# A change to a kernel

A Trainium2 kernel in raw Bass. Each change is traced through the code before it is run; then its result is given, and at the end why.

## The inputs

From the reference program:

~~~python
kernel_name = 'mk_cond_resid_d4_seqx_r4_03d825'
~~~

The reference program's inputs, by name, type and shape:

~~~text
x: float32 [64, 64, 512]
itok_B_1_198: int32 [64]
itok_B_0_7: int32 [64]
itok_B_0_6: int32 [64]
itok_B_0_3: int32 [64]
L0_cond_weights: float32 [200, 64, 64]
L1_cond_weights: float32 [8, 64, 64]
L2_cond_W: float32 [512, 512]
L2_cond_A: float32 [8, 16, 512]
L2_cond_Bm: float32 [8, 512, 16]
L2_cond_scalings: float32 [8]
L3_cond_W_base: float32 [512, 512]
L3_cond_Wt: float32 [512, 512]
L3_cond_A: float32 [4, 16, 512]
L3_cond_B_w: float32 [4, 512, 16]
L3_cond_Wp: float32 [512, 512]
L3_cond_scaling: float32 [4]
~~~

## The kernel

This version passes the check below.

~~~python
from contextlib import ExitStack
import concourse.bass as bass
from concourse import mybir
F32 = mybir.dt.float32
F32R = mybir.dt.float32r
I32 = mybir.dt.int32
ALU = mybir.AluOpType
ACT = mybir.ActivationFunctionType
ET = mybir.EngineType
NP = 32
KC = 4
NX = 4
NS = 4
NTA = 4
NV = 8
NM = 4
NY = 4
NO = 3
NU = 2
WARM = 4
QB = 4
NQ = NP // QB
CL_POOL = (1, 3)
A3T, B2T, B3T, A2T = 0, 256, 768, 1024
WA_COLS = 1536
ID, MB, MK, SC2, SC3, I2 = 0, 128, 130, 134, 135, 136
CC_COLS = 200
VROWS = 576
RG = 4
def build(nc, xT, wa, cc, w2, wbt, wt, wpt, w0t, w1, ivec, ireg, out):
    vd = nc.dram_tensor("v_table", (2 * VROWS, 512), F32).ap()
    vdr = vd.rearrange("(h r) n -> r h n", h=2)
    with ExitStack() as ctx:
        def sb(name, shape, dt=F32):
            return ctx.enter_context(nc.sbuf_tensor(name, shape, dt))
        def sem(name):
            return ctx.enter_context(nc.semaphore(name))
        X = sb("X", [128, NX, 2, KC, 128])
        XS = sb("XS", [128, NS, KC, 256], F32R)
        FH = sb("FH", [128, KC, 512], F32R)
        FL = sb("FL", [128, KC, 512], F32R)
        TA2 = sb("TA2", [128, 8, 8, 16], F32R)
        TE = sb("TE", [128, 4, 8, 16], F32R)
        TAP = sb("TAP", [128, NTA, 8, 64], F32R)
        VP = sb("VP", [128, NV, 512], F32R)
        G3S = VP[:, :, :].rearrange("p (k h) n -> p k h n", h=2)
        W0G = sb("W0G", [128, 2 * QB, 64])
        BD0 = sb("BD0", [128, 2 * QB, 128])
        BD1 = sb("BD1", [128, 2 * QB, 128])
        W1I = sb("W1I", [128, 8, 64])
        MS = sb("MS", [128, NM, 2, 128], F32R)
        YS = sb("YS", [128, NY, 2, 512], F32R)
        W2S = YS
        OUT = sb("OUT", [128, NO, 2, 512])
        WPT = OUT[:, 0:2, :, :].rearrange("p a b n -> p (a b) n")
        B2S = sb("B2S", [128, KC, 2, 128], F32R)
        B3S = sb("B3S", [128, KC, 2, 64], F32R)
        CU = sb("CU", [128, NU, 256])
        DU = sb("DU", [128, NU, 256])
        UU = sb("UU", [128, NU, 128])
        US = sb("US", [128, NU, 2, 128], F32R)
        WA = sb("WA", [128, WA_COLS])
        CC = sb("CC", [128, CC_COLS])
        W2 = sb("W2", [128, KC, 512])
        G3 = sb("G3", [128, KC, 512])
        WT = sb("WT", [128, KC, 512])
        T = WT
        W1R = sb("W1R", [128, 8, 64])
        PT = sb("PT", [128, KC, 2, 64])
        PTS = sb("PTS", [128, KC, 2, 64], F32R)
        HB = sb("HB", [128, 128], F32R)
        BPM = sb("BPM", [128, 4, 128], F32R)
        T3 = sb("T3", [128, 2, 512])
        BC = T3[:, 0, :]
        V3T = sb("V3T", [128, 2, 512], F32R)
        V2U = sb("V2U", [128, 512])
        WPS = sb("WPS", [128, KC, 2, 512], F32R)
        VTS = WPS
        IV = sb("IV", [128, 98], I32)
        IX = sb("IX", [128, 64], I32)
        IR = sb("IR", [1, 192], I32)
        bank = {n: ctx.enter_context(nc.psum_tensor(n, [128, 512], F32))
                for n in ("Y0", "Y1", "Y2", "Z0", "Z1", "U0", "U1", "M")}
        FB = [bank[n] for n in ("Y0", "Y1", "Z0", "Z1")]
        V2B, PB, V3B, BPB = bank["Y2"], bank["U0"], bank["U1"], bank["M"]
        CB = [bank[n] for n in ("U0", "U1", "M", "Y2")]
        BASEB, BTB = bank["U0"], bank["U1"]
        LASTB = [bank[f"Y{(NP - 3) % 3}"], bank[f"Y{(NP - 2) % 3}"]]
        def yb(i):
            return bank[f"Y{i % 3}"]
        def zb(i):
            return bank[f"Z{i % 2}"]
        def ub(i):
            return bank[f"U{i % 2}"]
        def f32(ap):
            return ap.bitcast(F32)
        def wa_k(at, n, k):
            return WA[:, at + n * k:at + n * (k + 1)]
        def ta2(h):
            return TA2[:, :, :, :].rearrange("p a (k h) r -> p h k a r", h=2)[:, h]
        def te(h):
            return TE[:, :, :, :].rearrange("p e (k h) r -> p h k e r", h=2)[:, h]
        def columns(h):
            return slice(256 * h, 256 * h + 256)
        sc2, sc3 = CC[:, SC2:SC2 + 1], CC[:, SC3:SC3 + 1]
        a2v = WA[:, A2T:A2T + 512].rearrange("p (k a r) -> p k a r", k=KC, a=8)
        b2v = WA[:, B2T:B2T + 512].rearrange("p (k n) -> p k n", k=KC)
        b3v = WA[:, B3T:B3T + 256].rearrange("p (k n) -> p k n", k=KC)
        ptb = PB[:, 0:256].rearrange("p (k n) -> p k n", k=KC)
        btb = BTB[:, 0:256].rearrange("p (k e r) -> p k e r", k=KC, e=4)
        dma_ir, dma_iv, dma_cc, dma_wa, dma_a2t, dma_w1, dma_vt = (
            sem(f"dma_{n}") for n in ("ir", "iv", "cc", "wa", "a2t", "w1", "vt"))
        dma_w2 = [sem(f"dma_w2_{k}") for k in range(KC)]
        dma_wbt = [sem(f"dma_wbt_{k}") for k in range(KC)]
        dma_wt = [sem(f"dma_wt_{k}") for k in range(KC)]
        dma_wpt = [sem(f"dma_wpt_{k}") for k in range(KC)]
        dma_x = [sem(f"dma_x{s}") for s in range(NX)]
        dma_out = [sem(f"dma_out{s}") for s in range(NO)]
        dma_v = [sem(f"dma_v{s}") for s in range(NV)]
        dma_w0 = [sem(f"dma_w0_{s}") for s in range(2)]
        pe_warm, pe_p, pe_v3, pe_bp, pe_v2, pe_c, pe_base, pe_f, pe_bt = (
            sem(f"pe_{n}") for n in ("warm", "p", "v3", "bp", "v2", "c", "base", "f", "bt"))
        pe_m, pe_lr1, pe_main, pe_lr2, pe_left, pe_last = (
            sem(f"pe_{n}") for n in ("m", "lr1", "main", "lr2", "left", "last"))
        act_w2h, act_g3h, act_b2h, act_b3h, act_wph, act_pt, act_v3x, act_bph, act_v3h = (
            sem(f"act_{n}") for n in ("w2h", "g3h", "b2h", "b3h", "wph", "pt", "v3x", "bph", "v3h"))
        act_a2h, act_v2u, act_ch, act_bc, act_fh, act_bth = (
            sem(f"act_{n}") for n in ("a2h", "v2u", "ch", "bc", "fh", "bth"))
        act_xh, act_mh, act_cu, act_uh, act_yh, act_out, act_last = (
            sem(f"act_{n}") for n in ("xh", "mh", "cu", "uh", "yh", "out", "last"))
        dve_zero, dve_g2, dve_g3, dve_g3h, dve_w2l, dve_g3l, dve_b2l, dve_b3l, dve_ix = (
            sem(f"dve_{n}") for n in ("zero", "g2", "g3", "g3h", "w2l", "g3l", "b2l", "b3l", "ix"))
        dve_wpl, dve_ptl, dve_v3a, dve_bpl, dve_bpm, dve_v3l, dve_a2l, dve_t, dve_cl = (
            sem(f"dve_{n}") for n in ("wpl", "ptl", "v3a", "bpl", "bpm", "v3l", "a2l", "t", "cl"))
        dve_fl, dve_btl, dve_w1i = (sem(f"dve_{n}") for n in ("fl", "btl", "w1i"))
        dve_xl, dve_tap, dve_ml, dve_du, dve_uu, dve_ul, dve_yl, dve_out = (
            sem(f"dve_{n}") for n in ("xl", "tap", "ml", "du", "uu", "ul", "yl", "out"))
        pool_zero, pool_cl, pool_bd = (sem(f"pool_{n}") for n in ("zero", "cl", "bd"))
        def wait_cl(eng, e):
            if e in CL_POOL:
                eng.wait_ge(pool_cl, CL_POOL.index(e) + 1)
            else:
                eng.wait_ge(dve_cl, e + 1 - sum(j < e for j in CL_POOL))
        def wait_out_slot(eng, g):
            if g >= NO:
                eng.wait_ge(dma_out[g % NO], 16 * (g // NO))
        def table_rows(eng_t, off, count, most):
            return nc.values_load_multi_w_load_instructions(
                IR[0:1, off:off + count], engines=[eng_t], min_val=0, max_val=most,
                skip_runtime_bounds_check_because="rows of the adapter tables, by the reference")[1]
        block = ctx.enter_context(nc.Block())
        @block.sync
        def _(sp):
            def load_x(g):
                if g >= NX:
                    sp.wait_ge(dve_xl, 2 * (g - NX) + 2)
                sp.dma_start(X[:, g % NX, :, :, :], xT[g]).then_inc(dma_x[g % NX], 16)
            def load_w2(k):
                sp.dma_start(W2[:, k, :], w2[:, k, :]).then_inc(dma_w2[k], 16)
            def load_g3(k):
                sp.dma_start(G3[:, k, :], wbt[:, k, :]).then_inc(dma_wbt[k], 16)
            sp.dma_start(CC[:, :], cc).then_inc(dma_cc, 16)
            load_w2(0)
            load_w2(1)
            load_g3(1)
            sp.dma_start(WA[:, 0:A2T], wa[:, 0:A2T]).then_inc(dma_wa, 16)
            for k in range(KC):
                sp.dma_start(WT[:, k, :], wt[:, k, :]).then_inc(dma_wt[k], 16)
            for k in range(KC):
                sp.dma_start(WPT[:, k, :], wpt[:, k, :]).then_inc(dma_wpt[k], 16)
            for k in range(2, KC):
                load_g3(k)
                load_w2(k)
            sp.dma_start(WA[:, A2T:WA_COLS], wa[:, A2T:WA_COLS]).then_inc(dma_a2t, 16)
            load_x(0)
            for h in range(2):
                sp.dma_start(W1R[64 * h:64 * h + 64, :, :], w1).then_inc(dma_w1, 16)
            load_x(1)
            sp.wait_ge(dve_v3l, 1)
            sp.dma_start(vdr[512:576], f32(V3T[0:64, :, :])).then_inc(dma_vt, 16)
            for e in range(4):
                wait_cl(sp, e)
                sp.dma_start(vdr[128 * e:128 * e + 128], f32(VTS[:, e, :, :])).then_inc(dma_vt, 16)
            for g in range(2, NX):
                load_x(g)
            for g in range(NP // 2 - 2):
                if g + NX < NP // 2:
                    load_x(g + NX)
                sp.wait_ge(act_out, 2 * g + 2)
                sp.dma_start(out[256 * g:256 * g + 256, :].rearrange("(j p) n -> p j n", p=128),
                             OUT[:, g % NO, :, :]).then_inc(dma_out[g % NO], 16)
            for i in range(NP - 4, NP - 2):
                sp.wait_ge(act_out, i + 1)
                sp.dma_start(out[128 * i:128 * i + 128, :], OUT[:, (i // 2) % NO, i % 2, :]
                             ).then_inc(dma_out[(i // 2) % NO], 16)
            i, slot = NP - 2, (NP // 2 - 1) % NO
            sp.wait_ge(dve_out, 1)
            sp.dma_start(out[128 * i:128 * i + 128, :], OUT[:, slot, 0, :]).then_inc(dma_out[slot], 16)
            i = NP - 1
            for h in range(2):
                sp.wait_ge(act_last, h + 1)
                sp.dma_start(out[128 * i:128 * i + 128, columns(h)], OUT[:, slot, 1, columns(h)]
                             ).then_inc(dma_out[slot], 16)
            for s in range(NO):
                parts = [2 if g == NP // 2 - 2 else 3 if g == NP // 2 - 1 else 1 for g in range(s, NP // 2, NO)]
                sp.wait_ge(dma_out[s], 16 * sum(parts))
        @block.tensor
        def _(pe):
            pe.wait_ge(dve_zero, 1)
            z = UU[:, :, :].rearrange("p a n -> p (a n)")
            for n in range(WARM):
                pe.matmul(V2B[:, 0:256], UU[:, 0, :], z, start=True, stop=True)
            pe.matmul(V2B[:, 0:128], UU[:, 0, :], z[:, 0:128], start=True, stop=True).then_inc(pe_warm, 1)
            def f_terms(k, l, r, c):
                return pe.matmul(FB[c][:, :], W2S[:, k, l, 128 * c:128 * c + 128], G3S[:, k, r, :],
                                 start=(k + l + r == 0), stop=(k == KC - 1 and r == 1))
            def f_high(k):
                if k == 0:
                    pe.wait_ge(dve_g3h, 1)
                else:
                    pe.wait_ge(act_g3h, k)
                    pe.wait_ge(act_w2h, k + 2)
                for c in (1, 2, 3, 0):
                    if k == 0 and c < 2:
                        pe.wait_ge(act_w2h, 2 - c)
                    f_terms(k, 0, 0, c)
            def f_low2(k):
                pe.wait_ge(dve_w2l, k + 1)
                for c in range(KC):
                    f_terms(k, 1, 0, c)
            def f_low3(k):
                pe.wait_ge(dve_g3l, k + 1)
                for c in range(KC):
                    f_terms(k, 0, 1, c)
            def v2(k):
                pe.wait_ge(dve_g3l, k + 1)
                for l, r in ((0, 0), (0, 1), (1, 0)):
                    last = pe.matmul(V2B[:, :], B2S[:, k, l, :], G3S[:, k, r, :],
                                     start=(k + l + r == 0), stop=(k == KC - 1 and l == 1))
                return last
            f_high(0)
            f_low3(0)
            f_low2(0)
            f_high(1)
            f_low2(1)
            f_low3(1)
            pe.wait_ge(dma_wa, 16)
            for c in range(KC):
                for k in range(KC):
                    if c == 0:
                        pe.wait_ge(dma_wt[k], 16)
                    last = pe.matmul(ptb[:, c, :], WT[:, k, 128 * c:128 * c + 128], wa_k(A3T, 64, k),
                                     start=(k == 0), stop=(k == KC - 1))
            last.then_inc(pe_p, 1)
            pe.wait_ge(dve_b3l, 1)
            for k in range(KC):
                pe.wait_ge(dve_wpl, k + 1)
                for r in range(2):
                    last = pe.matmul(V3B[:, :], B3S[:, k, :, :].rearrange("p h n -> p (h n)"), WPS[:, k, r, :],
                                     start=(k + r == 0), stop=(k + r == KC))
            last.then_inc(pe_v3, 1)
            pe.wait_ge(act_pt, 2)
            for k in range(KC):
                last = pe.matmul(BPB[:, 0:128], PT[:, k, :, :].rearrange("p o n -> p (o n)"), wa_k(B2T, 128, k),
                                 start=(k == 0), stop=(k == KC - 1))
            last.then_inc(pe_bp, 1)
            pe.wait_ge(dve_b2l, 1)
            pe.wait_ge(pe_warm, 1)
            for k in range(KC):
                last = v2(k)
            last.then_inc(pe_v2, 1)
            f_high(2)
            f_low2(2)
            f_low3(2)
            pe.wait_ge(dve_bpm, 1)
            pe.wait_ge(dve_v3l, 1)
            for e in range(4):
                if e == 3:
                    pe.wait_ge(act_v2u, 1)
                pe.matmul(CB[e][:, :], BPM[:, e, :], V3T[:, 0, :], start=True, stop=False)
                pe.matmul(CB[e][:, :], BPM[:, e, :], V3T[:, 1, :], start=False, stop=True).then_inc(pe_c, 1)
            pe.wait_ge(dve_ptl, 1)
            pe.wait_ge(dve_w2l, KC)
            pe.wait_ge(dve_t, 1)
            for k in range(KC):
                for r in range(2):
                    last = pe.matmul(BASEB[:, :], PTS[:, k, :, :].rearrange("p h n -> p (h n)"), W2S[:, k, r, :],
                                     start=(k + r == 0), stop=(k + r == KC))
            last.then_inc(pe_base, 1)
            for c in range(KC):
                f_terms(KC - 1, 0, 0, c)
                f_terms(KC - 1, 1, 0, c)
                f_terms(KC - 1, 0, 1, c).then_inc(pe_f, 1)
            pe.wait_ge(act_bc, 1)
            pe.wait_ge(dve_t, 2)
            for c in range(KC):
                last = pe.matmul(BTB[:, 64 * c:64 * c + 64], BC[:, 128 * c:128 * c + 128], CC[:, I2:I2 + 64],
                                 start=True, stop=True)
            last.then_inc(pe_bt, 1)
            def main(i):
                pe.wait_ge(dve_xl, i + 1)
                if i == 2:
                    pe.wait_ge(dve_t, 4)
                elif i >= 3:
                    pe.wait_ge(dve_yl, i - 2)
                for k in range(KC):
                    if i == 0:
                        pe.wait_ge(dve_fl, k + 1)
                    hi, lo = XS[:, i % NS, k, 0:128], XS[:, i % NS, k, 128:256]
                    pe.matmul(yb(i)[:, :], hi, FH[:, k, :], start=(k == 0), stop=False)
                    pe.matmul(yb(i)[:, :], hi, FL[:, k, :], start=False, stop=False)
                    last = pe.matmul(yb(i)[:, :], lo, FH[:, k, :], start=False, stop=False)
                last.then_inc(pe_main, 1)
            def m(i):
                pe.wait_ge(pool_bd, i // QB + 1)
                if i == 0:
                    pe.wait_ge(dve_t, 3)
                else:
                    pe.wait_ge(dve_ml, i)
                s = i % (2 * QB)
                pe.matmul(bank["M"][:, 0:128], BD0[:, s, :], BD1[:, s, :], start=True, stop=True).then_inc(pe_m, 1)
            def lr1(i):
                pe.wait_ge(dve_xl, i + 1)
                pe.wait_ge(dve_tap, i + 1)
                if i >= 2:
                    pe.wait_ge(dve_du, i - 1)
                for k in range(KC):
                    last = pe.matmul(ub(i)[:, 0:256],
                                     TAP[:, i % NTA, 2 * k:2 * k + 2, :].rearrange("p h n -> p (h n)"),
                                     XS[:, i % NS, k, :], start=(k == 0), stop=(k == KC - 1))
                last.then_inc(pe_lr1, 1)
            def lr2(i):
                pe.wait_ge(dve_ul, i + 1)
                pe.wait_ge(dma_v[i % NV], 16 * (i // NV + 1))
                pe.matmul(yb(i)[:, :], US[:, i % NU, 0, :], VP[:, i % NV, :], start=False, stop=False)
                pe.matmul(yb(i)[:, :], US[:, i % NU, 1, :], VP[:, i % NV, :], start=False, stop=True
                          ).then_inc(pe_lr2, 1)
            def left_terms(o, i, c):
                mh, ml = MS[:, i % NM, 0, :], MS[:, i % NM, 1, :]
                pe.matmul(o, mh, YS[:, i % NY, 0, c], start=True, stop=False)
                pe.matmul(o, mh, YS[:, i % NY, 1, c], start=False, stop=False)
                return pe.matmul(o, ml, YS[:, i % NY, 0, c], start=False, stop=True)
            def left(i):
                pe.wait_ge(dve_yl, i + 1)
                pe.wait_ge(dve_ml, i + 1)
                if i >= 2:
                    pe.wait_ge(act_out, i - 1)
                left_terms(zb(i)[:, :], i, slice(0, 512)).then_inc(pe_left, 1)
            main(0)
            m(0)
            main(1)
            lr1(0)
            lr1(1)
            main(2)
            lr2(0)
            lr2(1)
            lr1(2)
            m(1)
            lr1(3)
            left(0)
            for i in range(3, NP - 1):
                main(i)
                lr2(i - 1)
                lr1(i + 1)
                m(i - 1)
                left(i - 2)
            lr2(NP - 2)
            main(NP - 1)
            m(NP - 2)
            lr2(NP - 1)
            left(NP - 3)
            m(NP - 1)
            left(NP - 2)
            pe.wait_ge(dve_yl, NP)
            pe.wait_ge(dve_ml, NP)
            for h in range(2):
                left_terms(LASTB[h][:, 0:256], NP - 1, columns(h)).then_inc(pe_last, 1)
        @block.scalar
        def _(act):
            def copy(out_, in_):
                return act.activation(out_, in_, ACT.Copy)
            def xh(i):
                g = i // 2
                act.wait_ge(dma_x[g % NX], 16 * (g // NX + 1))
                if i >= NS:
                    act.wait_ge(pe_main, i - NS + 1)
                    act.wait_ge(pe_lr1, i - NS + 1)
                copy(XS[:, i % NS, :, 0:128], X[:, g % NX, i % 2, :, :]).then_inc(act_xh, 1)
            def cu(i):
                act.wait_ge(pe_lr1, i + 1)
                if i >= NU:
                    act.wait_ge(dve_du, i - NU + 1)
                copy(CU[0:64, i % NU, :], ub(i)[64:128, 0:256])
                copy(CU[64:128, i % NU, :], ub(i)[0:64, 0:256]).then_inc(act_cu, 1)
            def uh(i):
                act.wait_ge(dve_uu, i + 1)
                if i >= NU:
                    act.wait_ge(pe_lr2, i - NU + 1)
                for b in range(2):
                    c = slice(64 * b, 64 * b + 64)
                    last = act.activation(US[:, i % NU, 0, c], UU[:, i % NU, c], ACT.Copy,
                                          scale=CC[:, MB + b:MB + b + 1])
                last.then_inc(act_uh, 1)
            def mh(i):
                act.wait_ge(pe_m, i + 1)
                if i >= NM:
                    act.wait_ge(pe_left, i - NM + 1)
                copy(MS[:, i % NM, 0, :], bank["M"][:, 0:128]).then_inc(act_mh, 1)
            def yh(i):
                act.wait_ge(pe_lr2, i + 1)
                if i >= NY:
                    act.wait_ge(pe_left, i - NY + 1)
                copy(YS[:, i % NY, 0, :], yb(i)[:, :]).then_inc(act_yh, 1)
            def out_copy(i):
                act.wait_ge(pe_left, i + 1)
                wait_out_slot(act, i // 2)
                copy(OUT[:, (i // 2) % NO, i % 2, :], zb(i)[:, :]).then_inc(act_out, 1)
            def w2h(k):
                act.wait_ge(dve_g2, k + 1)
                copy(W2S[:, k, 0, :], W2[:, k, :]).then_inc(act_w2h, 1)
            def g3h(k):
                act.wait_ge(dve_g3, k + 1)
                copy(G3S[:, k, 0, :], G3[:, k, :]).then_inc(act_g3h, 1)
            def ch(e):
                act.wait_ge(dve_t, e + 1)
                copy(VTS[:, e, 0, :], T[:, e, :]).then_inc(act_ch, 1)
            def fh(c):
                act.wait_ge(pe_f, c + 1)
                copy(FH[:, c, :], FB[c][:, :]).then_inc(act_fh, 1)
            act.dma_start(G3[:, 0, :], wbt[:, 0, :]).then_inc(dma_wbt[0], 16)
            act.wait_ge(dma_w2[0], 16)
            copy(W2S[:, 0, 0, 128:512], W2[:, 0, 128:512]).then_inc(act_w2h, 1)
            act.wait_ge(dve_g2, 1)
            copy(W2S[:, 0, 0, 0:128], W2[:, 0, 0:128]).then_inc(act_w2h, 1)
            w2h(1)
            g3h(1)
            act.wait_ge(dma_wa, 16)
            copy(B2S[:, :, 0, :], b2v).then_inc(act_b2h, 1)
            copy(B3S[:, :, 0, :], b3v).then_inc(act_b3h, 1)
            for k in range(KC):
                act.wait_ge(dma_wpt[k], 16)
                copy(WPS[:, k, 0, :], WPT[:, k, :]).then_inc(act_wph, 1)
            g3h(2)
            act.wait_ge(pe_p, 1)
            copy(PTS[:, :, 0, :], ptb).then_inc(act_pt, 1)
            copy(PT[:, :, :, :], ptb.rearrange("p k (o n) -> p k o n", o=1).broadcast_to([128, KC, 2, 64])
                 ).then_inc(act_pt, 1)
            w2h(2)
            g3h(3)
            act.wait_ge(pe_v3, 1)
            copy(T3[0:64, 0, :], V3B[64:128, :])
            copy(T3[64:128, 0, :], V3B[0:64, :]).then_inc(act_v3x, 1)
            act.wait_ge(pe_bp, 1)
            copy(HB[:, :], BPB[:, 0:128]).then_inc(act_bph, 1)
            w2h(3)
            act.wait_ge(dma_cc, 16)
            act.wait_ge(dve_v3a, 1)
            act.activation(V3T[:, 0, :], T3[:, 1, :], ACT.Copy, scale=sc3).then_inc(act_v3h, 1)
            act.wait_ge(dma_a2t, 16)
            copy(ta2(0), a2v).then_inc(act_a2h, 1)
            act.wait_ge(pe_v2, 1)
            act.activation(V2U[:, :], V2B[:, :], ACT.Copy, scale=sc2).then_inc(act_v2u, 1)
            xh(0)
            ch(0)
            ch(1)
            ch(2)
            act.wait_ge(pe_base, 1)
            copy(BC[:, :], BASEB[:, :]).then_inc(act_bc, 1)
            ch(3)
            for c in range(KC):
                fh(c)
            act.wait_ge(pe_bt, 1)
            copy(te(0), btb).then_inc(act_bth, 1)
            xh(1)
            mh(0)
            xh(2)
            cu(0)
            cu(1)
            uh(0)
            uh(1)
            xh(3)
            yh(0)
            yh(1)
            cu(2)
            mh(1)
            uh(2)
            xh(4)
            xh(5)
            for i in range(3, NP):
                cu(i)
                if i > 3:
                    mh(i - 2)
                out_copy(i - 3)
                uh(i)
                if i + 3 < NP:
                    xh(i + 3)
                yh(i - 1)
            mh(NP - 2)
            yh(NP - 1)
            mh(NP - 1)
            out_copy(NP - 3)
            for h in range(2):
                act.wait_ge(pe_last, h + 1)
                wait_out_slot(act, NP // 2 - 1)
                copy(OUT[:, (NP // 2 - 1) % NO, 1, columns(h)], LASTB[h][:, 0:256]).then_inc(act_last, 1)
        @block.vector
        def _(dve):
            rows = {}
            def load_rows(g):
                a = table_rows(ET.DVE, 64 + 2 * RG * g, 2 * RG, 7)
                e = table_rows(ET.DVE, 128 + 2 * RG * g, 2 * RG, 3)
                for b in range(2 * RG):
                    rows[2 * RG * g + b] = (a[b], e[b])
            def minus(dst, src, high):
                return dve.tensor_tensor(dst, src, f32(high), ALU.subtract)
            def xl(i):
                dve.wait_ge(act_xh, i + 1)
                minus(XS[:, i % NS, :, 128:256], X[:, (i // 2) % NX, i % 2, :, :],
                      XS[:, i % NS, :, 0:128]).then_inc(dve_xl, 1)
            def tap(i):
                if i >= NTA:
                    dve.wait_ge(pe_lr1, i - NTA + 1)
                if i == 0:
                    dve.wait_ge(dve_btl, 1)
                    dve.wait_ge(dve_a2l, 1)
                for b in range(2):
                    a, e = rows[2 * i + b]
                    c = 32 * b
                    dve.tensor_copy(TAP[:, i % NTA, :, c:c + 16],
                                    TA2[:, bass.DynSlice(a, 1), :, :].rearrange("p o k r -> p (o k) r"))
                    last = dve.tensor_copy(TAP[:, i % NTA, :, c + 16:c + 32],
                                           TE[:, bass.DynSlice(e, 1), :, :].rearrange("p o k r -> p (o k) r"))
                last.then_inc(dve_tap, 1)
            def du(i):
                dve.wait_ge(act_cu, i + 1)
                if i >= NU:
                    dve.wait_ge(dve_uu, i - NU + 1)
                dve.tensor_tensor(DU[:, i % NU, :], ub(i)[:, 0:256], CU[:, i % NU, :], ALU.add).then_inc(dve_du, 1)
            def uu(i):
                dve.wait_ge(dve_du, i + 1)
                if i == 0:
                    dve.wait_ge(pe_warm, 1)
                if i >= NU:
                    dve.wait_ge(act_uh, i - NU + 1)
                    dve.wait_ge(dve_ul, i - NU + 1)
                d = DU[:, i % NU, :]
                dve.tensor_tensor(UU[:, i % NU, :], d[:, 0:128], d[:, 128:256], ALU.add).then_inc(dve_uu, 1)
            def ul(i):
                dve.wait_ge(act_uh, i + 1)
                for b in range(2):
                    c = slice(64 * b, 64 * b + 64)
                    last = dve.scalar_tensor_tensor(out=US[:, i % NU, 1, c], in0=UU[:, i % NU, c],
                                                    scalar=CC[:, MB + b:MB + b + 1],
                                                    in1=f32(US[:, i % NU, 0, c]), op0=ALU.mult, op1=ALU.subtract)
                last.then_inc(dve_ul, 1)
            def ml(i):
                dve.wait_ge(act_mh, i + 1)
                minus(MS[:, i % NM, 1, :], bank["M"][:, 0:128], MS[:, i % NM, 0, :]).then_inc(dve_ml, 1)
            def yl(i):
                dve.wait_ge(act_yh, i + 1)
                minus(YS[:, i % NY, 1, :], yb(i)[:, :], YS[:, i % NY, 0, :]).then_inc(dve_yl, 1)
            def g2(k):
                d = W2[:, k, 128 * k:128 * k + 128]
                dve.wait_ge(dma_w2[k], 16)
                dve.tensor_tensor(d, d, CC[:, ID:ID + 128], ALU.add).then_inc(dve_g2, 1)
            def g3(k):
                d = G3[:, k, 128 * k:128 * k + 128]
                dve.wait_ge(dma_wbt[k], 16)
                dve.tensor_tensor(d, d, CC[:, ID:ID + 128], ALU.add).then_inc(dve_g3, 1)
            def w2l(k):
                dve.wait_ge(act_w2h, k + 2)
                minus(W2S[:, k, 1, :], W2[:, k, :], W2S[:, k, 0, :]).then_inc(dve_w2l, 1)
            def g3l(k):
                if k == 0:
                    dve.wait_ge(dve_g3h, 1)
                else:
                    dve.wait_ge(act_g3h, k)
                minus(G3S[:, k, 1, :], G3[:, k, :], G3S[:, k, 0, :]).then_inc(dve_g3l, 1)
            def t(e):
                dve.wait_ge(pe_c, e + 1)
                if e == 0:
                    dve.wait_ge(act_v2u, 1)
                dve.scalar_tensor_tensor(out=T[:, e, :], in0=CB[e][:, :], scalar=sc2, in1=V2U[:, :],
                                         op0=ALU.mult, op1=ALU.add).then_inc(dve_t, 1)
            def cl(e):
                dve.wait_ge(act_ch, e + 1)
                minus(VTS[:, e, 1, :], T[:, e, :], VTS[:, e, 0, :]).then_inc(dve_cl, 1)
            def fl(c):
                dve.wait_ge(act_fh, c + 1)
                minus(FL[:, c, :], FB[c][:, :], FH[:, c, :]).then_inc(dve_fl, 1)
            dve.memset(UU[:, :, :], 0.0).then_inc(dve_zero, 1)
            dve.wait_ge(dma_cc, 16)
            g3(0)
            dve.wait_ge(dve_g3, 1)
            dve.tensor_copy(G3S[:, 0, 0, :], G3[:, 0, :]).then_inc(dve_g3h, 1)
            g2(0)
            g3l(0)
            w2l(0)
            g2(1)
            g3(1)
            w2l(1)
            g3l(1)
            dve.wait_ge(act_b2h, 1)
            minus(B2S[:, :, 1, :], b2v, B2S[:, :, 0, :]).then_inc(dve_b2l, 1)
            dve.wait_ge(act_b3h, 1)
            minus(B3S[:, :, 1, :], b3v, B3S[:, :, 0, :]).then_inc(dve_b3l, 1)
            dve.wait_ge(dma_iv, 16)
            dve.tensor_scalar(IX[:, 0:32], IV[:, 0:32], 64.0, None, ALU.mult)
            dve.tensor_scalar(IX[:, 32:64], IV[:, 32:64], 16.0, None, ALU.mult)
            dve.tensor_scalar(IV[:, 64:96], IV[:, 64:96], 128.0, None, ALU.mult).then_inc(dve_ix, 1)
            dve.wait_ge(dve_ix, 1)
            dve.tensor_tensor(IX[:, 0:32], IX[:, 0:32], IV[:, 96:97].broadcast_to([128, 32]), ALU.add
                              ).then_inc(dve_ix, 1)
            dve.tensor_tensor(IX[:, 32:64], IX[:, 32:64], IV[:, 64:96], ALU.add).then_inc(dve_ix, 1)
            dve.wait_ge(dve_ix, 3)
            dve.tensor_tensor(IX[:, 32:64], IX[:, 32:64], IV[:, 97:98].broadcast_to([128, 32]), ALU.add
                              ).then_inc(dve_ix, 1)
            for k in range(KC):
                dve.wait_ge(act_wph, k + 1)
                minus(WPS[:, k, 1, :], WPT[:, k, :], WPS[:, k, 0, :]).then_inc(dve_wpl, 1)
            g3(2)
            g2(2)
            g3l(2)
            dve.wait_ge(dma_ir, 16)
            load_rows(0)
            dve.wait_ge(act_pt, 2)
            minus(PTS[:, :, 1, :], PT[:, :, 0, :], PTS[:, :, 0, :]).then_inc(dve_ptl, 1)
            g3(3)
            w2l(2)
            g3l(3)
            g2(3)
            dve.wait_ge(act_v3x, 1)
            dve.tensor_tensor(T3[:, 1, :], V3B[:, :], T3[:, 0, :], ALU.add).then_inc(dve_v3a, 1)
            dve.wait_ge(act_bph, 1)
            minus(HB[64:128, :], BPB[64:128, 0:128], HB[64:128, :]).then_inc(dve_bpl, 1)
            dve.wait_ge(dve_bpl, 1)
            dve.tensor_tensor(BPM[:, :, :], f32(HB[:, :]).rearrange("p (o n) -> p o n", o=1).broadcast_to([128, 4, 128]),
                              CC[:, MK:MK + 4].rearrange("p (e o) -> p e o", o=1).broadcast_to([128, 4, 128]),
                              ALU.mult).then_inc(dve_bpm, 1)
            w2l(3)
            dve.wait_ge(act_v3h, 1)
            dve.scalar_tensor_tensor(out=V3T[:, 1, :], in0=T3[:, 1, :], scalar=sc3, in1=f32(V3T[:, 0, :]),
                                     op0=ALU.mult, op1=ALU.subtract).then_inc(dve_v3l, 1)
            dve.wait_ge(act_a2h, 1)
            minus(ta2(1), a2v, ta2(0)).then_inc(dve_a2l, 1)
            xl(0)
            dve.wait_ge(dma_w1, 32)
            dve.tensor_tensor(W1I[:, :, :], W1R[:, :, :],
                              CC[:, I2:I2 + 64].rearrange("p (o n) -> p o n", o=1).broadcast_to([128, 8, 64]),
                              ALU.add).then_inc(dve_w1i, 1)
            t(0)
            t(1)
            cl(0)
            t(2)
            t(3)
            fl(0)
            fl(1)
            cl(2)
            fl(2)
            fl(3)
            dve.wait_ge(act_bth, 1)
            minus(te(1), btb, te(0)).then_inc(dve_btl, 1)
            xl(1)
            tap(0)
            tap(1)
            xl(2)
            tap(2)
            ml(0)
            tap(3)
            du(0)
            uu(0)
            du(1)
            uu(1)
            ul(0)
            ul(1)
            xl(3)
            yl(0)
            yl(1)
            du(2)
            uu(2)
            ml(1)
            ul(2)
            load_rows(1)
            tap(4)
            xl(4)
            xl(5)
            for i in range(3, NP):
                du(i)
                uu(i)
                if i > 3:
                    ml(i - 2)
                ul(i)
                if i + 2 < NP:
                    if (i + 2) % RG == 0:
                        load_rows((i + 2) // RG)
                    tap(i + 2)
                if i + 3 < NP:
                    xl(i + 3)
                yl(i - 1)
            ml(NP - 2)
            yl(NP - 1)
            ml(NP - 1)
            i = NP - 2
            dve.wait_ge(pe_left, i + 1)
            wait_out_slot(dve, i // 2)
            dve.tensor_copy(OUT[:, (i // 2) % NO, 0, :], zb(i)[:, :]).then_inc(dve_out, 1)
        @block.gpsimd
        def _(pool):
            rows = {}
            def load_rows(g):
                for b, v in enumerate(table_rows(ET.Pool, 32 * g, 32, 7)):
                    rows[32 * g + b] = v
            def gather_w0(i):
                pool.indirect_dma_start(out=W0G[:, i % (2 * QB), :], out_offset=None, in_=w0t,
                                        in_offset=bass.IndirectOffsetOnAxis(ap=IX[:, i:i + 1], axis=0)
                                        ).then_inc(dma_w0[(i // QB) % 2], 16)
            def gather_v(i):
                if i >= NV:
                    pool.wait_ge(pe_lr2, i - NV + 1)
                pool.indirect_dma_start(out=f32(VP[:, i % NV, :]), out_offset=None, in_=vd,
                                        in_offset=bass.IndirectOffsetOnAxis(ap=IX[:, 32 + i:33 + i], axis=0)
                                        ).then_inc(dma_v[i % NV], 16)
            def diagonals(q):
                if q % 4 == 0:
                    pool.wait_ge(dma_ir, 16)
                    load_rows(q // 4)
                if q >= 2:
                    pool.wait_ge(pe_m, QB * (q - 1))
                for g in range(q, q + 1 if q < 2 else min(q + 2, NQ)):
                    pool.wait_ge(dma_w0[g % 2], 16 * QB * (g // 2 + 1))
                if q:
                    for i in range(0 if q == 1 else QB * (q - 1), QB * max(q, 2)):
                        pool.wait_ge(dma_v[i % NV], 16 * (i // NV + 1))
                for i in range(QB * q, QB * q + QB):
                    for b in range(2):
                        h = slice(64 * b, 64 * b + 64)
                        pool.tensor_copy(BD1[h, i % (2 * QB), h],
                                         W1I[h, bass.DynSlice(rows[2 * i + b], 1), :].rearrange("p o n -> p (o n)"))
                r = slice(QB * (q % 2), QB * (q % 2) + QB)
                for b in range(2):
                    h = slice(64 * b, 64 * b + 64)
                    last = pool.tensor_tensor(BD0[h, r, h], W0G[h, r, :],
                                              CC[h, 64 * b:64 * b + 64].rearrange("p (o n) -> p o n", o=1)
                                              .broadcast_to([64, QB, 64]), ALU.add)
                last.then_inc(pool_bd, 1)
            def cl(e):
                pool.wait_ge(act_ch, e + 1)
                pool.tensor_tensor(VTS[:, e, 1, :], T[:, e, :], f32(VTS[:, e, 0, :]), ALU.subtract).then_inc(pool_cl, 1)
            pool.dma_start(IR[:, :], ireg).then_inc(dma_ir, 16)
            pool.dma_start(IV[:, :], ivec).then_inc(dma_iv, 16)
            pool.memset(BD0[:, :, :], 0.0)
            pool.memset(BD1[:, :, :], 0.0).then_inc(pool_zero, 1)
            pool.wait_ge(dve_ix, 4)
            for i in range(QB):
                gather_w0(i)
            pool.wait_ge(pool_zero, 1)
            pool.wait_ge(dma_cc, 16)
            pool.wait_ge(dve_w1i, 1)
            diagonals(0)
            pool.wait_ge(pool_bd, 1)
            for e in CL_POOL:
                cl(e)
            for i in range(QB, 2 * QB):
                gather_w0(i)
            pool.wait_ge(dma_vt, 16 * 5)
            pool.wait_ge(pe_f, KC)
            for i in range(NV):
                gather_v(i)
            diagonals(1)
            pool.wait_ge(pool_bd, 2)
            for i in range(2 * QB, 3 * QB):
                gather_w0(i)
            for q in range(1, NQ):
                if q > 1:
                    pool.wait_ge(pool_bd, q + 1)
                    for i in range(QB * q, QB * q + QB):
                        gather_v(i)
                if q + 2 < NQ:
                    for i in range(QB * (q + 2), QB * (q + 3)):
                        gather_w0(i)
                if q < NQ - 1:
                    diagonals(q + 1)
def kernel(x, itok_B_1_198, itok_B_0_7, itok_B_0_6, itok_B_0_3, L0_cond_weights, L1_cond_weights,
           L2_cond_W, L2_cond_A, L2_cond_Bm, L2_cond_scalings, L3_cond_W_base, L3_cond_Wt, L3_cond_A,
           L3_cond_B_w, L3_cond_Wp, L3_cond_scaling):
    import numpy as np
    import concourse.bacc as bacc
    from concourse.bass_utils import run_bass_kernel_spmd
    f = lambda a: np.asarray(a)
    x = f(x)
    i0, i1, ia, ie = (f(a) for a in (itok_B_1_198, itok_B_0_7, itok_B_0_6, itok_B_0_3))
    def chunks(m):
        n = m.shape[1]
        return m.reshape(4, 128, n).transpose(1, 0, 2).reshape(128, 4 * n)
    a2, b2, a3, b3 = f(L2_cond_A), f(L2_cond_Bm), f(L3_cond_A), f(L3_cond_B_w)
    wa = np.concatenate([
        chunks(a3.transpose(2, 0, 1).reshape(512, 64)),
        chunks(b2.transpose(1, 0, 2).reshape(512, 128)),
        chunks(b3.transpose(1, 0, 2).reshape(512, 64)),
        chunks(a2.transpose(2, 0, 1).reshape(512, 128))], axis=1)
    p = np.arange(128)
    masks = ((p // 32) % 2)[:, None] == np.arange(2)[None, :]
    mk = ((p // 16) % 4)[:, None] == np.arange(4)[None, :]
    sc2 = np.repeat(f(L2_cond_scalings), 16)[:, None]
    sc3 = np.concatenate([np.repeat(f(L3_cond_scaling), 16)] * 2)[:, None]
    eye = np.eye(64, dtype=np.float32)
    cc = np.concatenate([np.eye(128, dtype=np.float32), masks.astype(np.float32), mk.astype(np.float32),
                         sc2, sc3, np.concatenate([eye, eye])], axis=1)
    xT = x.reshape(4096, 512).T.reshape(4, 128, 16, 2, 128).transpose(2, 1, 3, 0, 4)
    layer = (p // 16) % 2
    icon = np.stack([p % 64, (p // 64) * VROWS + layer * 512 + p % 16], axis=1).astype(np.int32)
    two, zero = (np.repeat(v.reshape(32, 2).T, 16, axis=0).reshape(2, 16, 32) for v in (ie, np.zeros_like(ie)))
    one = np.repeat(ia.reshape(32, 2).T, 16, axis=0).reshape(2, 16, 32)
    ivec = np.concatenate([
        np.repeat(i0.reshape(32, 2).T, 64, axis=0),
        np.concatenate([np.stack([one, two], axis=1).reshape(64, 32)] * 2),
        np.concatenate([np.stack([two, zero], axis=1).reshape(64, 32)] * 2),
        icon], axis=1)
    ireg = np.concatenate([i1, ia, ie])[None, :]
    arrays = {
        "xT": xT, "wa": wa, "cc": cc,
        "w2": chunks(f(L2_cond_W)), "wbt": chunks(f(L3_cond_W_base).T),
        "wt": chunks(f(L3_cond_Wt)), "wpt": chunks(f(L3_cond_Wp).T),
        "w0t": f(L0_cond_weights).transpose(0, 2, 1).reshape(12800, 64),
        "w1": f(L1_cond_weights).transpose(1, 0, 2),
        "ivec": ivec, "ireg": ireg,
    }
    arrays = {n: np.ascontiguousarray(a) for n, a in arrays.items()}
    nc = bacc.Bacc("TRN2", target_bir_lowering=False, num_devices=1)
    ap = {n: nc.dram_tensor(n, a.shape, mybir.dt.from_np(a.dtype), kind="ExternalInput").ap()
          for n, a in arrays.items()}
    out = nc.dram_tensor("out", (64, 64, 512), F32, kind="ExternalOutput").ap()
    for n in ("w2", "wbt", "wt", "wpt"):
        ap[n] = ap[n].rearrange("p (k n) -> p k n", k=4)
    build(nc, **ap, out=out.rearrange("b c t -> (b c) t"))
    r = run_bass_kernel_spmd(nc, [arrays], core_ids=[0])
    return r.results[0]["out"]
~~~

## The check

Each version is built for the chip and then run in the instruction-level simulator with its race detector on. The run must end, and the outputs must be finite and agree with the reference within bounds. A version can fail by a data race, a semaphore race, a deadlock, NaN or inf, wrong values, a read of memory that it has not written, or a refusal by the build. The simulator fills memory that was never written with NaN and refuses most reads of bytes that still belong to an earlier tile.

## Change 1, to the kernel above

~~~diff
--- before.py
+++ after.py
@@ -92,6 +92,8 @@
             return bank[f"Z{i % 2}"]
         def ub(i):
             return bank[f"U{i % 2}"]
+        def mb(i):
+            return bank["M"][:, 128 * (i % 2):128 * (i % 2) + 128]
         def f32(ap):
             return ap.bitcast(F32)
         def wa_k(at, n, k):
@@ -315,10 +317,10 @@
                 pe.wait_ge(pool_bd, i // QB + 1)
                 if i == 0:
                     pe.wait_ge(dve_t, 3)
-                else:
-                    pe.wait_ge(dve_ml, i)
+                elif i >= 2:
+                    pe.wait_ge(dve_ml, i - 1)
                 s = i % (2 * QB)
-                pe.matmul(bank["M"][:, 0:128], BD0[:, s, :], BD1[:, s, :], start=True, stop=True).then_inc(pe_m, 1)
+                pe.matmul(mb(i), BD0[:, s, :], BD1[:, s, :], start=True, stop=True).then_inc(pe_m, 1)
             def lr1(i):
                 pe.wait_ge(dve_xl, i + 1)
                 pe.wait_ge(dve_tap, i + 1)
@@ -357,14 +359,14 @@
             lr1(2)
             m(1)
             lr1(3)
-            left(0)
             for i in range(3, NP - 1):
                 main(i)
                 lr2(i - 1)
                 lr1(i + 1)
                 m(i - 1)
-                left(i - 2)
+                left(i - 3)
             lr2(NP - 2)
+            left(NP - 4)
             main(NP - 1)
             m(NP - 2)
             lr2(NP - 1)
@@ -405,7 +407,7 @@
                 act.wait_ge(pe_m, i + 1)
                 if i >= NM:
                     act.wait_ge(pe_left, i - NM + 1)
-                copy(MS[:, i % NM, 0, :], bank["M"][:, 0:128]).then_inc(act_mh, 1)
+                copy(MS[:, i % NM, 0, :], mb(i)).then_inc(act_mh, 1)
             def yh(i):
                 act.wait_ge(pe_lr2, i + 1)
                 if i >= NY:
@@ -490,12 +492,13 @@
                 cu(i)
                 if i > 3:
                     mh(i - 2)
-                out_copy(i - 3)
+                    out_copy(i - 4)
                 uh(i)
                 if i + 3 < NP:
                     xh(i + 3)
                 yh(i - 1)
             mh(NP - 2)
+            out_copy(NP - 4)
             yh(NP - 1)
             mh(NP - 1)
             out_copy(NP - 3)
@@ -555,7 +558,7 @@
                 last.then_inc(dve_ul, 1)
             def ml(i):
                 dve.wait_ge(act_mh, i + 1)
-                minus(MS[:, i % NM, 1, :], bank["M"][:, 0:128], MS[:, i % NM, 0, :]).then_inc(dve_ml, 1)
+                minus(MS[:, i % NM, 1, :], mb(i), MS[:, i % NM, 0, :]).then_inc(dve_ml, 1)
             def yl(i):
                 dve.wait_ge(act_yh, i + 1)
                 minus(YS[:, i % NY, 1, :], yb(i)[:, :], YS[:, i % NY, 0, :]).then_inc(dve_yl, 1)
~~~

### Trace

**Step 1. Hunks in order.**
- `mb(i)` is new: columns 0:128 (even i) or 128:256 (odd i) of `bank["M"]`. As fp32 these are bytes 0–511 and 512–1023 of one 2 KiB bank.
- `m(i)`: the wait `dve_ml >= i` (i >= 1) becomes `dve_ml >= i - 1` (i >= 2). i = 1 loses its wait. The output is `mb(i)`.
- PE order: `left(0)` leaves the prologue, the loop runs `left(i - 3)`, and `left(NP - 4)` follows `lr2(NP - 2)`. Touches `Z0/Z1`, `pe_left`, `MS`, `YS`.
- `mh(i)` reads `mb(i)`.
- ACT order: `out_copy(i - 4)` for i > 3, then `out_copy(NP - 4)` after `mh(NP - 2)`. Touches `act_out`, `OUT`.
- `ml(i)` reads `mb(i)`.

**Step 2. Are the new operands legal and written first?** `mb(i)` is `[128,128]` fp32 inside one bank, a legal matmul output and a legal ACT/DVE read. `m(i)` writes exactly the half that `mh(i)` reads after `pe_m >= i+1`, and `ml(i)` follows `act_mh >= i+1`. `start=True` clears written-bits for the bank, not data, and each product is one matmul, so the other half's data stays. Values are sound.

**Step 3. Is each half protected against overwrite?** `m(i)` waits `dve_ml >= i-1`, so `ml(i-2)`, the last reader of the same half, is complete. `m(2)` needs `ml(0)` and `m(31)` needs `ml(29)`. `mh(i-2)` precedes `ml(i-2)`. At byte level this closes.

**Step 4. Does `m(1)` without a wait meet `t(2)` or `ml(0)`?** Bank M was last used by `CB[2]`, read by `t(2)`. `m(0)` waits `dve_t >= 3`, and PE is in order, so `t(2)` is done. Before `m(1)`, PE runs `lr2(0)`, which waits `dve_ul >= 1`. DVE issues `ml(0)` before `ul(0)`, and its queue is strict FIFO. `ml(0)` is therefore behind `m(1)` even by bank.

**Step 5. Can `m(i)` meet readers of the other half in bank M?** The halves share a physical bank and all four quadrants. The Trainium skill's page "PSUM — Partial Sum Buffer" says that a TensorE write and a ScalarE or VectorE access to one bank and quadrant at once collide even at disjoint columns, so the guard must be by bank and quadrant.
- `m(2)`, PE trip i = 3: `main(3)`, `lr2(2)`, `lr1(4)`, `m(2)`. `lr2(2)` waits `dve_ul >= 3`. DVE issued `ml(1)` just before `ul(2)`. Ordered after `ml(1)`, and so after `mh(1)`.
- `m(3)`, PE trip i = 4: its own wait is `dve_ml >= 2`, that is `ml(1)`. `main(4)` needs `dve_xl >= 5` and `dve_yl >= 2`. `lr2(3)` needs `dve_ul >= 4`, from `ul(3)` in DVE trip 3. `lr1(5)` needs `dve_xl >= 6`, `dve_tap >= 6` (`tap(5)`, DVE trip 3) and `dve_du >= 4` (`du(3)`). `pool_bd >= 1` does not involve DVE's M reads. `left(0)`, in PE trip 3, needs `dve_ml >= 1`.
- `ml(2)` is issued in DVE trip 4, after `du(4)` and `uu(4)`. DVE trip 3 holds no `ml`, because of `if i > 3`. None of the waits above reaches it.
- `mh(2)` is in ACT trip 4 after `cu(4)`. It waits `pe_m >= 3`, which orders it after `m(2)` only. No ACT signal required by PE before `m(3)` comes later than it: `act_out >= 1` is first required by `left(2)`, in PE trip 5.

So `m(3)` writing M columns 128:256 is unordered with `mh(2)` and `ml(2)` reading M columns 0:128.

**Step 6. Does the steady state close it?** In PE trip i, `m(i-1)` stands behind `ul(i-1)` and `tap(i+1)`, both DVE trip i-1, whose `ml` is `ml(i-3)`. The reader `ml(i-2)` is in DVE trip i. At i = 15, `m(14)` waits `dve_ml >= 13`, leaving `ml(13)` open. At the end, `m(31)` waits `dve_ml >= 30`, while `ml(30)` needs 31. `left(29)` before it asks only `dve_ml >= 30`. The old wait `dve_ml >= i` was the line that ordered these pairs, so the opening recurs in each trip from `m(3)`.

**Step 7. Do the moved `left` calls deadlock?** PE issues left(0..27) in trips 3..30, then 28, 29, 30 and the last pair: none missing. `left(i-3)` waits `act_out >= i-4`, i.e. `out_copy(i-5)`, issued in ACT trip i-1. ACT trip i has `out_copy(i-4)` waiting on left(i-4), PE trip i-1. `yh(i-1)` needs `pe_left >= i-4`, i.e. left(i-5), PE trip i-2. `mh(i-2)` needs left(i-6). Tail: `left(29)` waits `act_out >= 28`, met by `out_copy(27)` in ACT trip 31. `left(30)` waits 29, met by `out_copy(28)`. No cycle.

**Step 8. Z, MS, YS, OUT reuse.** Z: `left(2)` waits `out_copy(0)` through `act_out >= 1`. `MS` and `YS` keep their `pe_left` waits with four slots. `act_out` totals 28 + 1 + 1 = 30, and SP's last `act_out` wait is `act_out >= 30`. `load_x(g+5)` comes after `act_out >= 2g+2`, reached in ACT trip 2g+5, while `xh(2g+10)` is in trip 2g+7. All hold.

**Step 9. Last banks.** `LASTB` is Y2 and Y0. The final pair waits `dve_yl >= 32`, so both are drained. That code's use of two banks for two halves contrasts with `mb`.

**Step 10. Weighing.** Semaphore counts, values and progress hold. The one fault is bank M: from `m(3)`, PE writes one half while ACT or DVE may read the other, with nothing ordering them by bank. The forecast is a race report for a PSUM bank conflict. The remaining doubt is whether the detector judges disjoint columns by bank or by byte.

Verdict before the run: it fails with a data race (chance of passing: 17 in 100).

### Result

The version failed with a data race.

~~~text
PsumBankConflict: PSUM bank conflict (core 0): PE WRITE(M) and the earlier Activation READ(M) both use PSUM bank 7, partitions 0-31, and nothing orders them: the earlier instruction is Activation instruction #64 and engine PE is only synchronized with Activation instructions through #59.
Prior Instruction I-1520 : ACT Activation wait:S[pe_m]>=3 out=[dt.float32r@MS_set+512:[[1024, 128], [1, 128]]] in=[dt.float32@M_set:[[512, 128], [1, 128]], 0, 1, 0] func=ActivationFunctionType.Copy  update:S[act_mh]++1
Current Instruction I-448 :  PE Matmult wait:S[dve_ml]>=2 out=[dt.float32@M_set+128:[[512, 128], [1, 128]]] in=[dt.float32@BD1_set+384:[[1024, 128], [1, 128]], dt.float32@BD0_set+384:[[1024, 128], [1, 128]]] start_tensor_calc=True stop_tensor_calc=True tile_size=(128, 128) tile_position=(0, 0)  update:S[pe_m]++1
~~~

## Why change 1 failed

Another version passed the same check. Against the failing version (the hunks that bear on the fault; 6 others are left out):

~~~diff
--- before.py
+++ after.py
@@ -92,8 +92,6 @@
             return bank[f"Z{i % 2}"]
         def ub(i):
             return bank[f"U{i % 2}"]
-        def mb(i):
-            return bank["M"][:, 128 * (i % 2):128 * (i % 2) + 128]
         def f32(ap):
             return ap.bitcast(F32)
         def wa_k(at, n, k):
@@ -313,14 +311,16 @@
                     pe.matmul(yb(i)[:, :], hi, FL[:, k, :], start=False, stop=False)
                     last = pe.matmul(yb(i)[:, :], lo, FH[:, k, :], start=False, stop=False)
                 last.then_inc(pe_main, 1)
-            def m(i):
-                pe.wait_ge(pool_bd, i // QB + 1)
-                if i == 0:
+            def m(j):
+                pe.wait_ge(pool_bd, 2 * j // QB + 1)
+                if j == 0:
                     pe.wait_ge(dve_t, 3)
-                elif i >= 2:
-                    pe.wait_ge(dve_ml, i - 1)
-                s = i % (2 * QB)
-                pe.matmul(mb(i), BD0[:, s, :], BD1[:, s, :], start=True, stop=True).then_inc(pe_m, 1)
+                else:
+                    pe.wait_ge(dve_ml, j)
+                for b in range(2):
+                    s = (2 * j + b) % (2 * QB)
+                    pe.matmul(bank["M"][:, 128 * b:128 * b + 128], BD0[:, s, :], BD1[:, s, :],
+                              start=True, stop=True).then_inc(pe_m, 1)
             def lr1(i):
                 pe.wait_ge(dve_xl, i + 1)
                 pe.wait_ge(dve_tap, i + 1)
@@ -403,11 +401,12 @@
                     last = act.activation(US[:, i % NU, 0, c], UU[:, i % NU, c], ACT.Copy,
                                           scale=CC[:, MB + b:MB + b + 1])
                 last.then_inc(act_uh, 1)
-            def mh(i):
-                act.wait_ge(pe_m, i + 1)
-                if i >= NM:
-                    act.wait_ge(pe_left, i - NM + 1)
-                copy(MS[:, i % NM, 0, :], mb(i)).then_inc(act_mh, 1)
+            def mh(j):
+                act.wait_ge(pe_m, 2 * j + 2)
+                if 2 * j >= NM:
+                    act.wait_ge(pe_left, 2 * j - NM + 2)
+                s = 2 * j % NM
+                copy(MS[:, s:s + 2, 0, :], bank["M"][:, 0:256].rearrange("p (b n) -> p b n", b=2)).then_inc(act_mh, 1)
             def yh(i):
                 act.wait_ge(pe_lr2, i + 1)
                 if i >= NY:
@@ -556,9 +554,11 @@
                                                     scalar=CC[:, MB + b:MB + b + 1],
                                                     in1=f32(US[:, i % NU, 0, c]), op0=ALU.mult, op1=ALU.subtract)
                 last.then_inc(dve_ul, 1)
-            def ml(i):
-                dve.wait_ge(act_mh, i + 1)
-                minus(MS[:, i % NM, 1, :], mb(i), MS[:, i % NM, 0, :]).then_inc(dve_ml, 1)
+            def ml(j):
+                dve.wait_ge(act_mh, j + 1)
+                s = 2 * j % NM
+                minus(MS[:, s:s + 2, 1, :], bank["M"][:, 0:256].rearrange("p (b n) -> p b n", b=2),
+                      MS[:, s:s + 2, 0, :]).then_inc(dve_ml, 1)
             def yl(i):
                 dve.wait_ge(act_yh, i + 1)
                 minus(YS[:, i % NY, 1, :], yb(i)[:, :], YS[:, i % NY, 0, :]).then_inc(dve_yl, 1)
~~~

The message names `m(3)` and `mh(2)`. The PE matmult waits `dve_ml>=2`, writes M+128 and reads `BD0`+384, slot 3. The ACT copy waits `pe_m>=3` and writes `MS`+512, slot 2.

`mb(i)` puts odd tiles in columns 128:256, but both halves are in bank 7, on the same partitions. `dve_ml >= i - 1` lets `m(3)` start once `ml(1)` is done. `mh(2)` waits only for `m(2)`, and nothing PE waited on before `m(3)` follows `mh(2)`. The earlier kernel's `dve_ml >= i` made `m(3)` wait for `ml(2)`, and so for `mh(2)`.

The deciding rule, from the PSUM skill page and the message, is that engines must be ordered by bank and quadrant, not by column.

The repair drops `mb`. `m(j)` waits `dve_ml >= j`, so `ml(j-1)` has read both halves of the earlier pair. It then issues both matmuls, and `mh(j)` waits `pe_m >= 2 * j + 2`, after both. `ml(j)` follows `act_mh`. That is real ordering, a cure.

A chip can be harmed: by the skill page such an overlap raises `PSUM_COLLISION` (status 1004), and colliding reads mostly return wrong data. Whether the two overlap in time on a chip was not run.

The trace in hindsight. The forecast was right. Step 5 decided it: it named `m(3)` against `mh(2)`, the pair in the message, by recounting the waits `dve_ml >= 2`, `dve_ul >= 4`, `dve_tap >= 6` and `dve_du >= 4`. No step's conclusion is found false, but the last sentence of step 4 has the order the wrong way round: `ml(0)` completes before `m(1)`, it is not behind it. Step 10's doubt, whether the detector "judges disjoint columns by bank or by byte", is settled: by bank, with partitions 0-31 named. The `ml(2)` pair of step 5 and the later trips of step 6 follow from the code, but the message does not name them; the run stopped at the first pair. Steps 7 and 8, progress and slot reuse, were not tested to the end by this failing run.

To carry over. When a PSUM tile is double-buffered by columns of one bank and the writer's wait is loosened by one, check the writer against ScalarE and VectorE readers of the other half. Disjoint columns do not make that bank and quadrant safe.
